# Reordering the tower's layers across batch tiles, and splitting the 351 feature pairs into three equal blocks

A Trainium2 kernel in raw Bass, reviewed for correctness before it was run.

## The reference

~~~python
import numpy as np
import jax
import jax.numpy as jnp
def _softmax(x, axis=-1):
    return jax.nn.softmax(x, axis=axis)
def _gelu(x):
    return jax.nn.gelu(x, approximate=True)
def _silu(x):
    return jax.nn.silu(x)
def _sigmoid(x):
    return jax.nn.sigmoid(x)
def _layernorm(x, axis=-1, eps=1e-05):
    m = jnp.mean(x, axis=axis, keepdims=True)
    v = jnp.var(x, axis=axis, keepdims=True)
    return (x - m) / jnp.sqrt(v + eps)
def _scatter_add(tgt, idx, src, axis=0):
    return tgt.at[idx].add(src)
def _segment_sum(src, seg, n):
    return jax.ops.segment_sum(src, seg, n)
kernel_name = 'mk_dlrm_tower_d1_rec_r8_0fa301'
def setup_inputs(seed: int=0):
    np.random.seed(seed)
    _w = jnp.asarray
    def _rec_inputs():
        import jax
        import jax.numpy as jnp
        _tk = jax.random.key(seed)
        ids = jnp.stack([jax.random.randint(jax.random.fold_in(_tk, 200 + f), (512,), 0, v, jnp.int32) for f, v in enumerate([1250, 125000, 1250, 1250, 1250, 1000, 1250, 1250, 1000, 12500, 12500, 1000, 1250, 1250, 1250, 12500, 12500, 1250, 1000, 1250, 1250, 12500, 1250, 1250, 1000, 12500])], axis=1)
        tbl_0 = 0.05 * jax.random.normal(jax.random.fold_in(_tk, 500 + 0), (1250, 128), jnp.float32)
        tbl_1 = 0.05 * jax.random.normal(jax.random.fold_in(_tk, 500 + 1), (125000, 128), jnp.float32)
        tbl_2 = 0.05 * jax.random.normal(jax.random.fold_in(_tk, 500 + 2), (1250, 128), jnp.float32)
        tbl_3 = 0.05 * jax.random.normal(jax.random.fold_in(_tk, 500 + 3), (1250, 128), jnp.float32)
        tbl_4 = 0.05 * jax.random.normal(jax.random.fold_in(_tk, 500 + 4), (1250, 128), jnp.float32)
        tbl_5 = 0.05 * jax.random.normal(jax.random.fold_in(_tk, 500 + 5), (1000, 128), jnp.float32)
        tbl_6 = 0.05 * jax.random.normal(jax.random.fold_in(_tk, 500 + 6), (1250, 128), jnp.float32)
        tbl_7 = 0.05 * jax.random.normal(jax.random.fold_in(_tk, 500 + 7), (1250, 128), jnp.float32)
        tbl_8 = 0.05 * jax.random.normal(jax.random.fold_in(_tk, 500 + 8), (1000, 128), jnp.float32)
        tbl_9 = 0.05 * jax.random.normal(jax.random.fold_in(_tk, 500 + 9), (12500, 128), jnp.float32)
        tbl_10 = 0.05 * jax.random.normal(jax.random.fold_in(_tk, 500 + 10), (12500, 128), jnp.float32)
        tbl_11 = 0.05 * jax.random.normal(jax.random.fold_in(_tk, 500 + 11), (1000, 128), jnp.float32)
        tbl_12 = 0.05 * jax.random.normal(jax.random.fold_in(_tk, 500 + 12), (1250, 128), jnp.float32)
        tbl_13 = 0.05 * jax.random.normal(jax.random.fold_in(_tk, 500 + 13), (1250, 128), jnp.float32)
        tbl_14 = 0.05 * jax.random.normal(jax.random.fold_in(_tk, 500 + 14), (1250, 128), jnp.float32)
        tbl_15 = 0.05 * jax.random.normal(jax.random.fold_in(_tk, 500 + 15), (12500, 128), jnp.float32)
        tbl_16 = 0.05 * jax.random.normal(jax.random.fold_in(_tk, 500 + 16), (12500, 128), jnp.float32)
        tbl_17 = 0.05 * jax.random.normal(jax.random.fold_in(_tk, 500 + 17), (1250, 128), jnp.float32)
        tbl_18 = 0.05 * jax.random.normal(jax.random.fold_in(_tk, 500 + 18), (1000, 128), jnp.float32)
        tbl_19 = 0.05 * jax.random.normal(jax.random.fold_in(_tk, 500 + 19), (1250, 128), jnp.float32)
        tbl_20 = 0.05 * jax.random.normal(jax.random.fold_in(_tk, 500 + 20), (1250, 128), jnp.float32)
        tbl_21 = 0.05 * jax.random.normal(jax.random.fold_in(_tk, 500 + 21), (12500, 128), jnp.float32)
        tbl_22 = 0.05 * jax.random.normal(jax.random.fold_in(_tk, 500 + 22), (1250, 128), jnp.float32)
        tbl_23 = 0.05 * jax.random.normal(jax.random.fold_in(_tk, 500 + 23), (1250, 128), jnp.float32)
        tbl_24 = 0.05 * jax.random.normal(jax.random.fold_in(_tk, 500 + 24), (1000, 128), jnp.float32)
        tbl_25 = 0.05 * jax.random.normal(jax.random.fold_in(_tk, 500 + 25), (12500, 128), jnp.float32)
        _rk = jax.random.fold_in(_tk, 7)
        r_dense_features = -0.000520686 + 1.00062 * jax.random.normal(jax.random.fold_in(_rk, 101), (512, 128), jnp.float32)
        W_top1 = 0.0405887 * jax.random.normal(jax.random.fold_in(_tk, 801), (607, 512), jnp.float32)
        W_top2 = 0.0441942 * jax.random.normal(jax.random.fold_in(_tk, 802), (512, 256), jnp.float32)
        W_top3 = 0.0625 * jax.random.normal(jax.random.fold_in(_tk, 803), (256, 1), jnp.float32)
        b_top1 = jnp.zeros((512,), jnp.float32)
        b_top2 = jnp.zeros((256,), jnp.float32)
        return (r_dense_features, ids, tbl_0, tbl_1, tbl_2, tbl_3, tbl_4, tbl_5, tbl_6, tbl_7, tbl_8, tbl_9, tbl_10, tbl_11, tbl_12, tbl_13, tbl_14, tbl_15, tbl_16, tbl_17, tbl_18, tbl_19, tbl_20, tbl_21, tbl_22, tbl_23, tbl_24, tbl_25, W_top1, b_top1, W_top2, b_top2, W_top3)
    r_dense_features, ids, tbl_0, tbl_1, tbl_2, tbl_3, tbl_4, tbl_5, tbl_6, tbl_7, tbl_8, tbl_9, tbl_10, tbl_11, tbl_12, tbl_13, tbl_14, tbl_15, tbl_16, tbl_17, tbl_18, tbl_19, tbl_20, tbl_21, tbl_22, tbl_23, tbl_24, tbl_25, W_top1, b_top1, W_top2, b_top2, W_top3 = _rec_inputs()
    def _L0_rec_setup():
        import jax, jax.numpy as jnp
        import numpy as np
        B, F, D = (2048, 26, 128)
        key = jax.random.key(seed)
        k1, k2 = jax.random.split(key)
        dense_features = jax.random.normal(k1, (B, D), dtype=jnp.float32)
        sparse_features = jax.random.normal(k2, (B, F, D), dtype=jnp.float32)
        return {'dense_features': dense_features, 'sparse_features': sparse_features}
    _L0_rec_all = _L0_rec_setup()
    _L0_rec_in = {k: v for k, v in _L0_rec_all.items() if k in ()}
    del _L0_rec_all
    return {'r_dense_features': r_dense_features, 'ids': ids, 'tbl_0': tbl_0, 'tbl_1': tbl_1, 'tbl_2': tbl_2, 'tbl_3': tbl_3, 'tbl_4': tbl_4, 'tbl_5': tbl_5, 'tbl_6': tbl_6, 'tbl_7': tbl_7, 'tbl_8': tbl_8, 'tbl_9': tbl_9, 'tbl_10': tbl_10, 'tbl_11': tbl_11, 'tbl_12': tbl_12, 'tbl_13': tbl_13, 'tbl_14': tbl_14, 'tbl_15': tbl_15, 'tbl_16': tbl_16, 'tbl_17': tbl_17, 'tbl_18': tbl_18, 'tbl_19': tbl_19, 'tbl_20': tbl_20, 'tbl_21': tbl_21, 'tbl_22': tbl_22, 'tbl_23': tbl_23, 'tbl_24': tbl_24, 'tbl_25': tbl_25, 'W_top1': W_top1, 'b_top1': b_top1, 'W_top2': W_top2, 'b_top2': b_top2, 'W_top3': W_top3}
def reference(r_dense_features, ids, tbl_0, tbl_1, tbl_2, tbl_3, tbl_4, tbl_5, tbl_6, tbl_7, tbl_8, tbl_9, tbl_10, tbl_11, tbl_12, tbl_13, tbl_14, tbl_15, tbl_16, tbl_17, tbl_18, tbl_19, tbl_20, tbl_21, tbl_22, tbl_23, tbl_24, tbl_25, W_top1, b_top1, W_top2, b_top2, W_top3):
    import jax
    import jax.numpy as jnp
    def _L0_rec_ref(dense_features, sparse_features):
        import jax, jax.numpy as jnp
        import numpy as np
        B, F, D = (2048, 26, 128)
        combined = jnp.concatenate([dense_features[:, None, :], sparse_features], axis=1)
        interactions = jnp.einsum('bfd,bgd->bfg', combined, combined)
        iu0, iu1 = np.triu_indices(F + 1, k=1)
        interactions_flat = interactions[:, iu0, iu1]
        return jnp.concatenate([dense_features, interactions_flat], axis=1)
    e = jnp.stack([tbl_0[ids[:, 0]], tbl_1[ids[:, 1]], tbl_2[ids[:, 2]], tbl_3[ids[:, 3]], tbl_4[ids[:, 4]], tbl_5[ids[:, 5]], tbl_6[ids[:, 6]], tbl_7[ids[:, 7]], tbl_8[ids[:, 8]], tbl_9[ids[:, 9]], tbl_10[ids[:, 10]], tbl_11[ids[:, 11]], tbl_12[ids[:, 12]], tbl_13[ids[:, 13]], tbl_14[ids[:, 14]], tbl_15[ids[:, 15]], tbl_16[ids[:, 16]], tbl_17[ids[:, 17]], tbl_18[ids[:, 18]], tbl_19[ids[:, 19]], tbl_20[ids[:, 20]], tbl_21[ids[:, 21]], tbl_22[ids[:, 22]], tbl_23[ids[:, 23]], tbl_24[ids[:, 24]], tbl_25[ids[:, 25]]], axis=1)
    z = _L0_rec_ref(r_dense_features, e)
    z = z.reshape(z.shape[0], -1)
    h = jnp.concatenate([z, r_dense_features], axis=1)
    h = jnp.maximum(h @ W_top1 + b_top1, 0.0)
    h = jnp.maximum(h @ W_top2 + b_top2, 0.0)
    y = h @ W_top3
    return y
_drawn_inputs = setup_inputs
def setup_inputs(seed=0):
    import zlib
    import numpy as np
    out = dict(_drawn_inputs(seed))
    spreads = {'b_top1': (0.0, 0.1), 'b_top2': (0.0, 0.1)}
    factors = {}
    for name, (base, spread) in spreads.items():
        noise = np.random.default_rng([zlib.crc32(name.encode()), seed]).standard_normal(out[name].shape)
        drawn = base * np.exp(spread * noise) if base else spread * noise
        out[name] = jnp.asarray(drawn.astype(out[name].dtype))
    for name, factor in factors.items():
        out[name] = (out[name] * factor).astype(out[name].dtype)
    return out
~~~

## The kernel before

This version passed the check below.

~~~python
import concourse.bass as bass
from concourse import mybir
from contextlib import ExitStack
BATCH, DIM = 512, 128
TABLES = 26
FEATURES = TABLES + 1
P = 128
TILES = BATCH // P
HIDDEN1, HIDDEN2 = 512, 256
H1C, H2C = HIDDEN1 // P, HIDDEN2 // P
SLOTS = 34
STAT0, STAT = 2, 32
MOVING = 29
REPEATED = SLOTS - FEATURES
ROWS_OF = {5: 1000, 8: 1000, 11: 1000, 18: 1000, 24: 1000, 0: 1250, 2: 1250}
ONE_HOT = list(ROWS_OF)
GATHERED = [n for n in range(TABLES) if n not in ONE_HOT]
CHUNK = 125
MOST_CHUNKS = max(ROWS_OF.values()) // CHUNK
CLASS_FEATURE = [0] + [1 + n for n in ONE_HOT + GATHERED]
GATHER0 = 1 + len(ONE_HOT)
GROUPS = [list(range(c, min(c + 4, FEATURES))) for c in range(GATHER0, FEATURES, 4)]
FILL = [GROUPS[0:2], GROUPS[2:3], GROUPS[3:4], GROUPS[4:]]
HOT_RING = 6
RECTS = [(2, 27, 1, 5, False), (2, 19, 6, 8, False), (21, 8, 6, 8, True)]
PAIRS = FEATURES * (FEATURES - 1) // 2
PAIR_TILES = [(at, min(P, PAIRS - at)) for at in range(0, PAIRS, P)]
def pair_rows():
    rows = []
    for c0, nc_, k0, nk, _ in RECTS:
        for c in range(c0, c0 + nc_):
            for k in range(k0, k0 + nk):
                i, j = sorted((CLASS_FEATURE[c % FEATURES], CLASS_FEATURE[(c + k) % FEATURES]))
                rows.append(DIM + i * FEATURES - i * (i + 1) // 2 + j - i - 1)
    return rows
def dlrm_tower_kernel(nc, dense, ids, hot_ids, tables, w_dense, w_pairs, b1, w2, b2, w3, out):
    f32, i32, f32r = mybir.dt.float32, mybir.dt.int32, mybir.dt.float32r
    ALU, ACT = mybir.AluOpType, mybir.ActivationFunctionType
    with ExitStack() as ctx:
        def sb(name, shape, dt=f32):
            return ctx.enter_context(nc.sbuf_tensor(name, shape, dt))
        def ps(name, shape):
            return ctx.enter_context(nc.psum_tensor(name, shape, f32))
        def sem(name):
            return ctx.enter_context(nc.semaphore(name))
        ids_sb = sb("ids_sb", [P, TILES, TABLES], i32)
        hot_ids_sb = sb("hot_ids_sb", [CHUNK, len(ONE_HOT), BATCH], i32)
        table = sb("table", [CHUNK, 3, MOST_CHUNKS, DIM])
        table_hi = sb("table_hi", [CHUNK, 2, MOST_CHUNKS, DIM], f32r)
        table_lo = sb("table_lo", [CHUNK, 2, MOST_CHUNKS, DIM], f32r)
        hot = sb("hot", [CHUNK, HOT_RING, BATCH], f32r)
        row_no_int = sb("row_no_int", [CHUNK, 2, MOST_CHUNKS], i32)
        row_no = sb("row_no", [CHUNK, 2, MOST_CHUNKS])
        dense_sb = sb("dense_sb", [P, TILES, DIM])
        rows = sb("rows", [P, 2, len(GATHERED), DIM])
        feat = sb("feat", [DIM, BATCH, SLOTS])
        gram = sb("gram", [P, MOVING, STAT])
        pairs = sb("pairs", [P, PAIRS])
        pairs_t = sb("pairs_t", [P, len(PAIR_TILES), P])
        ident = sb("ident", [P, P])
        w1d = sb("w1d", [P, 2, HIDDEN1])
        w1x = sb("w1x", [P, HIDDEN1])
        w1p = sb("w1p", [P, len(PAIR_TILES), HIDDEN1])
        w2_sb = sb("w2_sb", [P, H1C, HIDDEN2])
        w3_sb = sb("w3_sb", [P, H2C])
        b1_sb = sb("b1_sb", [P, H1C])
        b2_sb = sb("b2_sb", [P, H2C])
        h1 = sb("h1", [P, H1C, P])
        h2 = sb("h2", [P, H2C, P])
        y_sb = sb("y_sb", [1, BATCH])
        rows_ps = ps("rows_ps", [P, 2, 4, P])
        gram_ps = ps("gram_ps", [P, P // 4, STAT])
        pairs_ps = ps("pairs_ps", [P, 4, P])
        dense_ps = ps("dense_ps", [P, TILES, P])
        h2_ps = ps("h2_ps", [P, H2C, 4 * P])
        y_ps = h2_ps[0:1, 0, P:2 * P]
        h1_ps = [dense_ps[:, 0, :], gram_ps[:, 0:4, :].rearrange("p a b -> p (a b)"),
                 gram_ps[:, P // 8:P // 8 + 4, :].rearrange("p a b -> p (a b)"), pairs_ps[:, 0, :]]
        hot_ps = [h2_ps[:, 1, :], pairs_ps[:, :, :].rearrange("p a b -> p (a b)")]
        ids_in, dense_in, w1_in, w2_in = sem("ids_in"), sem("dense_in"), sem("w1_in"), sem("w2_in")
        hot_ids_in = [sem(f"hot_ids_in_{q}") for q in range(len(ONE_HOT))]
        table_in = [sem(f"table_in_{q}") for q in range(len(ONE_HOT))]
        gathered = [[sem(f"gathered_{t}_{g}") for g in range(len(GROUPS))] for t in range(TILES)]
        ident_zero, ident_ready = sem("ident_zero"), sem("ident_ready")
        row_no_int_ready, row_no_ready = sem("row_no_int_ready"), sem("row_no_ready")
        hi_ready, lo_ready, hot_ready, hot_used = sem("hi_ready"), sem("lo_ready"), sem("hot_ready"), sem("hot_used")
        dense_turned, hot_done, hot_feat_ready = sem("dense_turned"), sem("hot_done"), sem("hot_feat_ready")
        w1x_ready = sem("w1x_ready")
        rows_turned, feat_ready = sem("rows_turned"), sem("feat_ready")
        gram_done, gram_ready, packed = sem("gram_done"), sem("gram_ready"), sem("packed")
        pairs_turned, pairs_ready = sem("pairs_turned"), sem("pairs_ready")
        h1_done, h1_even, h1_odd = sem("h1_done"), sem("h1_even"), sem("h1_odd")
        h2_done, h2_even, h2_odd = sem("h2_done"), sem("h2_even"), sem("h2_odd")
        y_done, y_ready, stored = sem("y_done"), sem("y_ready"), sem("stored")
        NG = len(GROUPS)
        def chunks(q):
            return ROWS_OF[ONE_HOT[q]] // CHUNK
        def chunks_before(q):
            return sum(chunks(n) for n in range(q))
        block = ctx.enter_context(nc.Block())
        @block.sync
        def _(sp):
            sp.dma_start(ids_sb[:, :, :], ids.rearrange("(t p) f -> p t f", p=P)).then_inc(ids_in, 16)
            def load_table(q):
                rows_of = tables[ONE_HOT[q]].rearrange("(p k) d -> p k d", p=CHUNK)
                for lo, hi in ((0, 112), (112, CHUNK)):
                    sp.dma_start(table[lo:hi, q % 3, 0:chunks(q), :], rows_of[lo:hi]).then_inc(table_in[q], 16)
                sp.dma_start(hot_ids_sb[:, q, :], hot_ids[q:q + 1, :].partition_broadcast(CHUNK)
                             ).then_inc(hot_ids_in[q], 16)
            load_table(0)
            sp.dma_start(dense_sb[:, :, :], dense.rearrange("(t p) d -> p t d", p=P)).then_inc(dense_in, 16)
            load_table(1)
            load_table(2)
            sp.dma_start(w1d[:, :, :], w_dense.rearrange("(s p) n -> p s n", p=P)).then_inc(w1_in, 16)
            for n, (at, count) in enumerate(PAIR_TILES):
                sp.dma_start(w1p[0:count, n, :], w_pairs[at:at + count, :]).then_inc(w1_in, 16)
            sp.dma_start(b1_sb[:, :], b1).then_inc(w1_in, 16)
            sp.dma_start(w2_sb[:, :, :], w2.rearrange("(c p) n -> p c n", p=P)).then_inc(w2_in, 16)
            sp.dma_start(b2_sb[:, :], b2).then_inc(w2_in, 16)
            sp.dma_start(w3_sb[:, :], w3).then_inc(w2_in, 16)
            for q in range(3, len(ONE_HOT)):
                sp.wait_ge(lo_ready, q - 2)
                load_table(q)
            sp.wait_ge(y_ready, TILES)
            sp.dma_start(out.rearrange("b o -> o b"), y_sb[:, :]).then_inc(stored, 16)
            sp.wait_ge(stored, 16)
        @block.gpsimd
        def _(pool):
            for n, k in enumerate((8, 10)):
                last = nc.gpsimd.iota(row_no_int[:, n, 0:k], pattern=[[1, k]], base=0, channel_multiplier=k)
            last.then_inc(row_no_int_ready, 1)
            pool.wait_ge(ident_zero, 1)
            nc.gpsimd.affine_select(out=ident[:, :], in_=ident[:, :], compare_op=ALU.not_equal, fill=1.0, base=0,
                                    pattern=[[-1, P]], channel_multiplier=1).then_inc(ident_ready, 1)
            pool.wait_ge(ids_in, 16)
            for t in range(TILES):
                for g, group in enumerate(GROUPS):
                    if t >= 2:
                        pool.wait_ge(rows_turned, (t - 2) * NG + g + 1)
                    for c in group:
                        f = CLASS_FEATURE[c]
                        nc.gpsimd.indirect_dma_start(
                            rows[:, t % 2, c - GATHER0, :], None, tables[f - 1],
                            bass.IndirectOffsetOnAxis(ap=ids_sb[:, t, f - 1:f], axis=0),
                        ).then_inc(gathered[t][g], 16)
        @block.tensor
        def _(pe):
            def turn_dense():
                pe.wait_ge(ident_ready, 1)
                pe.wait_ge(dense_in, 16)
                for t in range(TILES):
                    last = nc.tensor.transpose(dense_ps[:, t, :], dense_sb[:, t, :], ident[:, :])
                last.then_inc(dense_turned, 1)
            def hot_products(q):
                if q >= 2:
                    pe.wait_ge(hot_feat_ready, q - 1)
                pe.wait_ge(hi_ready, q + 1)
                pe.wait_ge(lo_ready, q + 1)
                for k in range(chunks(q)):
                    n = chunks_before(q) + k
                    pe.wait_ge(hot_ready, n + 1)
                    nc.tensor.matmul(hot_ps[q % 2], table_hi[:, q % 2, k, :], hot[:, n % HOT_RING, :],
                                     start=k == 0, stop=False)
                    last = nc.tensor.matmul(hot_ps[q % 2], table_lo[:, q % 2, k, :], hot[:, n % HOT_RING, :],
                                            start=False, stop=k == chunks(q) - 1)
                    last.then_inc(hot_used, 1)
            def turn_rows(t, groups):
                for group in groups:
                    g = GROUPS.index(group)
                    n = t * NG + g
                    pe.wait_ge(gathered[t][g], 16 * len(group))
                    if n >= 2:
                        pe.wait_ge(feat_ready, n - 1)
                    for s, c in enumerate(group):
                        last = nc.tensor.transpose(rows_ps[:, n % 2, s, :], rows[:, t % 2, c - GATHER0, :], ident[:, :])
                    last.then_inc(rows_turned, 1)
            def gram_products(t):
                pe.wait_ge(feat_ready, (t + 1) * NG)
                if t == 0:
                    pe.wait_ge(hot_feat_ready, 1 + len(ONE_HOT))
                if t >= 1:
                    pe.wait_ge(gram_ready, t)
                for i in range(P // 4):
                    for j in range(4):
                        b = t * P + 32 * j + i
                        last = nc.tensor.matmul(gram_ps[32 * j:32 * j + STAT, i, 0:MOVING],
                                                feat[:, b, STAT0:STAT0 + STAT], feat[:, b, 0:MOVING],
                                                start=True, stop=True)
                last.then_inc(gram_done, 1)
            def turn_pairs(t):
                pe.wait_ge(packed, t + 1)
                if t >= 1:
                    pe.wait_ge(h1_odd, 2 * t)
                for n, (at, count) in enumerate(PAIR_TILES):
                    last = nc.tensor.transpose(pairs_ps[0:count, n, :], pairs[:, at:at + count], ident[:, :])
                last.then_inc(pairs_turned, 1)
            def layer1_dense(t):
                if t == 0:
                    pe.wait_ge(w1_in, 16 * (2 + len(PAIR_TILES)))
                    pe.wait_ge(w1x_ready, 1)
                    pe.wait_ge(hot_feat_ready, 1)
                pe.wait_ge(gram_ready, t + 1)
                for m in range(H1C - 1):
                    nc.tensor.matmul(h1_ps[m], w1x[:, m * P:(m + 1) * P], feat[:, t * P:(t + 1) * P, 0],
                                     start=True, stop=False)
            def layer1_pairs(t):
                pe.wait_ge(pairs_ready, t + 1)
                for m in range(H1C):
                    if m == H1C - 1:
                        nc.tensor.matmul(h1_ps[m], w1x[:, m * P:(m + 1) * P], feat[:, t * P:(t + 1) * P, 0],
                                         start=True, stop=False)
                    for n, (at, count) in enumerate(PAIR_TILES):
                        last = nc.tensor.matmul(h1_ps[m], w1p[0:count, n, m * P:(m + 1) * P],
                                                pairs_t[0:count, n, :], start=False,
                                                stop=n == len(PAIR_TILES) - 1)
                    last.then_inc(h1_done, 1)
            def layer2(t):
                if t == 0:
                    pe.wait_ge(w2_in, 48)
                if t >= 1:
                    pe.wait_ge(h2_even, t)
                    pe.wait_ge(h2_odd, t)
                    pe.wait_ge(y_ready, t)
                for k in range(H1C):
                    pe.wait_ge(h1_odd if k % 2 else h1_even, 2 * t + k // 2 + 1)
                    for m in range(H2C):
                        last = nc.tensor.matmul(h2_ps[:, m, 0:P], w2_sb[:, k, m * P:(m + 1) * P], h1[:, k, :],
                                                start=k == 0, stop=k == H1C - 1)
                last.then_inc(h2_done, 1)
            def layer3(t):
                for k in range(H2C):
                    pe.wait_ge(h2_odd if k % 2 else h2_even, t + 1)
                    last = nc.tensor.matmul(y_ps, w3_sb[:, k:k + 1], h2[:, k, :],
                                            start=k == 0, stop=k == H2C - 1)
                last.then_inc(y_done, 1)
            turn_dense()
            for q in range(len(ONE_HOT)):
                hot_products(q)
                turn_rows(0, GROUPS[q - 1:q] if q >= 1 else [])
            turn_rows(0, GROUPS[len(ONE_HOT) - 1:])
            for t in range(TILES):
                fill = FILL if t + 1 < TILES else [[]] * len(FILL)
                gram_products(t)
                turn_rows(t + 1, fill[0])
                turn_pairs(t)
                turn_rows(t + 1, fill[1])
                layer1_dense(t)
                layer1_pairs(t)
                turn_rows(t + 1, fill[2])
                layer2(t)
                turn_rows(t + 1, fill[3])
                layer3(t)
        @block.scalar
        def _(act):
            def split_hi(q):
                act.wait_ge(table_in[q], 32)
                if q >= 2:
                    act.wait_ge(hot_used, chunks_before(q - 1))
                    act.wait_ge(lo_ready, q - 1)
                nc.scalar.copy(table_hi[:, q % 2, 0:chunks(q), :], table[:, q % 3, 0:chunks(q), :]
                               ).then_inc(hi_ready, 1)
            def keep_class(c, src):
                if c < REPEATED:
                    nc.scalar.copy(feat[:, :, FEATURES + c], src)
                nc.scalar.copy(feat[:, :, c], src).then_inc(hot_feat_ready, 1)
            def keep_rows(t, groups):
                for group in groups:
                    n = t * NG + GROUPS.index(group)
                    act.wait_ge(rows_turned, n + 1)
                    c0, k = group[0], len(group)
                    own = feat[:, t * P:(t + 1) * P, :]
                    again = min(c0 + k, REPEATED) - c0
                    if again > 0:
                        nc.scalar.copy(own[:, :, FEATURES + c0:FEATURES + c0 + again].rearrange("d b s -> d s b"),
                                       rows_ps[:, n % 2, 0:again, :])
                    nc.scalar.copy(own[:, :, c0:c0 + k].rearrange("d b s -> d s b"),
                                   rows_ps[:, n % 2, 0:k, :]).then_inc(feat_ready, 1)
            split_hi(0)
            act.wait_ge(dense_turned, 1)
            keep_class(0, dense_ps[:, :, :].rearrange("d t b -> d (t b)"))
            split_hi(1)
            for q in range(len(ONE_HOT)):
                act.wait_ge(hot_used, chunks_before(q + 1))
                keep_class(1 + q, hot_ps[q % 2])
                if q + 2 < len(ONE_HOT):
                    split_hi(q + 2)
                keep_rows(0, GROUPS[q - 1:q] if q >= 1 else [])
            keep_rows(0, GROUPS[len(ONE_HOT) - 1:])
            for t in range(TILES):
                fill = FILL if t + 1 < TILES else [[]] * len(FILL)
                keep_rows(t + 1, fill[0])
                keep_rows(t + 1, fill[1])
                if t == 0:
                    act.wait_ge(w1_in, 16 * (2 + len(PAIR_TILES)))
                for m in range(0, H1C, 2):
                    act.wait_ge(h1_done, H1C * t + m + 1)
                    nc.scalar.activation(h1[:, m, :], h1_ps[m], ACT.Relu, bias=b1_sb[:, m:m + 1]
                                         ).then_inc(h1_even, 1)
                keep_rows(t + 1, fill[2])
                act.wait_ge(h2_done, t + 1)
                if t == 0:
                    act.wait_ge(w2_in, 48)
                nc.scalar.activation(h2[:, 0, :], h2_ps[:, 0, 0:P], ACT.Relu, bias=b2_sb[:, 0:1]).then_inc(h2_even, 1)
                keep_rows(t + 1, fill[3])
                act.wait_ge(y_done, t + 1)
                nc.scalar.copy(y_sb[0:1, t * P:(t + 1) * P], y_ps).then_inc(y_ready, 1)
        @block.vector
        def _(dve):
            def split_lo(q):
                dve.wait_ge(hi_ready, q + 1)
                if q >= 2:
                    dve.wait_ge(hot_used, chunks_before(q - 1))
                nc.vector.tensor_tensor(table_lo[:, q % 2, 0:chunks(q), :], table[:, q % 3, 0:chunks(q), :],
                                        table_hi[:, q % 2, 0:chunks(q), :], ALU.subtract).then_inc(lo_ready, 1)
            def make_hot(q):
                dve.wait_ge(hot_ids_in[q], 16)
                for k in range(chunks(q)):
                    n = chunks_before(q) + k
                    if n >= HOT_RING:
                        dve.wait_ge(hot_used, n - HOT_RING + 1)
                    nc.vector.tensor_scalar(hot[:, n % HOT_RING, :], hot_ids_sb[:, q, :],
                                            row_no[:, (8, 10).index(chunks(q)), k:k + 1], None, ALU.is_equal
                                            ).then_inc(hot_ready, 1)
            nc.vector.memset(ident[:, :], 0.0).then_inc(ident_zero, 1)
            dve.wait_ge(row_no_int_ready, 1)
            for n, k in enumerate((8, 10)):
                last = nc.vector.tensor_copy(row_no[:, n, 0:k], row_no_int[:, n, 0:k])
            last.then_inc(row_no_ready, 1)
            dve.wait_ge(row_no_ready, 1)
            for q in range(len(ONE_HOT)):
                split_lo(q)
                make_hot(q)
            dve.wait_ge(w1_in, 16 * (2 + len(PAIR_TILES)))
            nc.vector.tensor_tensor(w1x[:, :], w1d[:, 0, :], w1d[:, 1, :], ALU.add).then_inc(w1x_ready, 1)
            for t in range(TILES):
                dve.wait_ge(gram_done, t + 1)
                nc.vector.transpose(gram[:, :, :], gram_ps[:, :, 0:MOVING].rearrange("p i c -> p c i")
                                    ).then_inc(gram_ready, 1)
                dve.wait_ge(gram_ready, t + 1)
                if t >= 1:
                    dve.wait_ge(pairs_turned, t)
                at = 0
                for c0, cols, k0, dists, mirrored in RECTS:
                    if mirrored:
                        first = STAT * (c0 + k0 - FEATURES) + c0 - STAT0
                    else:
                        first = STAT * c0 + c0 + k0 - STAT0
                    v = gram[:, :, :]
                    src = bass.AP(v.tensor, v.offset + first,
                                  [list(v.ap[0]), [STAT + 1, cols], [STAT if mirrored else 1, dists]])
                    last = nc.vector.tensor_copy(
                        pairs[:, at:at + cols * dists].rearrange("p (c k) -> p c k", c=cols), src)
                    at += cols * dists
                last.then_inc(packed, 1)
                dve.wait_ge(pairs_turned, t + 1)
                for n, (at, count) in enumerate(PAIR_TILES):
                    last = nc.vector.tensor_copy(pairs_t[0:count, n, :], pairs_ps[0:count, n, :])
                last.then_inc(pairs_ready, 1)
                for m in range(1, H1C, 2):
                    dve.wait_ge(h1_done, H1C * t + m + 1)
                    nc.vector.tensor_scalar(h1[:, m, :], h1_ps[m], b1_sb[:, m:m + 1], 0.0, ALU.add, ALU.max
                                            ).then_inc(h1_odd, 1)
                if t == 0:
                    dve.wait_ge(w2_in, 48)
                dve.wait_ge(h2_done, t + 1)
                nc.vector.tensor_scalar(h2[:, 1, :], h2_ps[:, 1, 0:P], b2_sb[:, 1:2], 0.0, ALU.add, ALU.max
                                        ).then_inc(h2_odd, 1)
def kernel(**inputs):
    import numpy as np
    import concourse.bacc as bacc
    from concourse import mybir as mb
    from concourse.bass_utils import run_bass_kernel_spmd
    nc = bacc.Bacc("TRN2", target_bir_lowering=False, num_devices=1)
    arrays = {}
    def given(name, a):
        a = np.ascontiguousarray(a)
        arrays[name] = a
        return nc.dram_tensor(name, a.shape, mb.dt.from_np(a.dtype), kind="ExternalInput").ap()
    w1 = np.asarray(inputs["W_top1"])
    args = [
        given("dense", inputs["r_dense_features"]),
        given("ids", inputs["ids"]),
        given("hot_ids", np.asarray(inputs["ids"]).T[ONE_HOT]),
        [given(f"tbl_{n}", inputs[f"tbl_{n}"]) for n in range(TABLES)],
        given("w_dense", np.concatenate([w1[:DIM], w1[DIM + PAIRS:]])),
        given("w_pairs", w1[pair_rows()]),
        given("b1", np.asarray(inputs["b_top1"]).reshape(H1C, P).T),
        given("w2", inputs["W_top2"]),
        given("b2", np.asarray(inputs["b_top2"]).reshape(H2C, P).T),
        given("w3", np.asarray(inputs["W_top3"]).reshape(H2C, P).T),
    ]
    out = nc.dram_tensor("out", (BATCH, 1), mb.dt.float32, kind="ExternalOutput").ap()
    dlrm_tower_kernel(nc, *args, out)
    done = run_bass_kernel_spmd(nc, [arrays], core_ids=[0])
    return done.results[0]["out"]
~~~

## The change

The change software-pipelines the top layers: layer 2 and layer 3 of tile t-1 now run inside tile t, layer 2 filling the time in which VectorE turns and packs the Gram products, and layer 1's dense part starts as soon as the Gram banks are free. The 351 pairs are cut into three blocks of 117 instead of 128, 128 and 95, so one DMA loads the pair weights and one VectorE copy evacuates the turned pairs. The row transposes of the next tile are regrouped into three fill slots to match the new order.

~~~diff
--- before.py
+++ after.py
@@ -19,13 +19,14 @@
 MOST_CHUNKS = max(ROWS_OF.values()) // CHUNK
 CLASS_FEATURE = [0] + [1 + n for n in ONE_HOT + GATHERED]
 GATHER0 = 1 + len(ONE_HOT)
 GROUPS = [list(range(c, min(c + 4, FEATURES))) for c in range(GATHER0, FEATURES, 4)]
-FILL = [GROUPS[0:2], GROUPS[2:3], GROUPS[3:4], GROUPS[4:]]
+FILL = [GROUPS[0:1], GROUPS[1:3], GROUPS[3:]]
 HOT_RING = 6
 RECTS = [(2, 27, 1, 5, False), (2, 19, 6, 8, False), (21, 8, 6, 8, True)]
 PAIRS = FEATURES * (FEATURES - 1) // 2
-PAIR_TILES = [(at, min(P, PAIRS - at)) for at in range(0, PAIRS, P)]
+PAIR_TILES = 3
+PAIR_ROWS = PAIRS // PAIR_TILES
 def pair_rows():
     rows = []
     for c0, nc_, k0, nk, _ in RECTS:
         for c in range(c0, c0 + nc_):
@@ -55,13 +56,13 @@
         rows = sb("rows", [P, 2, len(GATHERED), DIM])
         feat = sb("feat", [DIM, BATCH, SLOTS])
         gram = sb("gram", [P, MOVING, STAT])
         pairs = sb("pairs", [P, PAIRS])
-        pairs_t = sb("pairs_t", [P, len(PAIR_TILES), P])
+        pairs_t = sb("pairs_t", [PAIR_ROWS, PAIR_TILES, P])
         ident = sb("ident", [P, P])
         w1d = sb("w1d", [P, 2, HIDDEN1])
         w1x = sb("w1x", [P, HIDDEN1])
-        w1p = sb("w1p", [P, len(PAIR_TILES), HIDDEN1])
+        w1p = sb("w1p", [PAIR_ROWS, PAIR_TILES, HIDDEN1])
         w2_sb = sb("w2_sb", [P, H1C, HIDDEN2])
         w3_sb = sb("w3_sb", [P, H2C])
         b1_sb = sb("b1_sb", [P, H1C])
         b2_sb = sb("b2_sb", [P, H2C])
@@ -111,10 +112,9 @@
             sp.dma_start(dense_sb[:, :, :], dense.rearrange("(t p) d -> p t d", p=P)).then_inc(dense_in, 16)
             load_table(1)
             load_table(2)
             sp.dma_start(w1d[:, :, :], w_dense.rearrange("(s p) n -> p s n", p=P)).then_inc(w1_in, 16)
-            for n, (at, count) in enumerate(PAIR_TILES):
-                sp.dma_start(w1p[0:count, n, :], w_pairs[at:at + count, :]).then_inc(w1_in, 16)
+            sp.dma_start(w1p[:, :, :], w_pairs.rearrange("(n p) h -> p n h", p=PAIR_ROWS)).then_inc(w1_in, 16)
             sp.dma_start(b1_sb[:, :], b1).then_inc(w1_in, 16)
             sp.dma_start(w2_sb[:, :, :], w2.rearrange("(c p) n -> p c n", p=P)).then_inc(w2_in, 16)
             sp.dma_start(b2_sb[:, :], b2).then_inc(w2_in, 16)
             sp.dma_start(w3_sb[:, :], w3).then_inc(w2_in, 16)
@@ -178,9 +178,10 @@
                 pe.wait_ge(feat_ready, (t + 1) * NG)
                 if t == 0:
                     pe.wait_ge(hot_feat_ready, 1 + len(ONE_HOT))
                 if t >= 1:
-                    pe.wait_ge(gram_ready, t)
+                    pe.wait_ge(h1_even, 2 * t)
+                    pe.wait_ge(h1_odd, 2 * t)
                 for i in range(P // 4):
                     for j in range(4):
                         b = t * P + 32 * j + i
                         last = nc.tensor.matmul(gram_ps[32 * j:32 * j + STAT, i, 0:MOVING],
@@ -190,14 +191,15 @@
             def turn_pairs(t):
                 pe.wait_ge(packed, t + 1)
                 if t >= 1:
                     pe.wait_ge(h1_odd, 2 * t)
-                for n, (at, count) in enumerate(PAIR_TILES):
-                    last = nc.tensor.transpose(pairs_ps[0:count, n, :], pairs[:, at:at + count], ident[:, :])
+                for n in range(PAIR_TILES):
+                    last = nc.tensor.transpose(pairs_ps[0:PAIR_ROWS, n, :],
+                                               pairs[:, n * PAIR_ROWS:(n + 1) * PAIR_ROWS], ident[:, :])
                 last.then_inc(pairs_turned, 1)
             def layer1_dense(t):
                 if t == 0:
-                    pe.wait_ge(w1_in, 16 * (2 + len(PAIR_TILES)))
+                    pe.wait_ge(w1_in, 48)
                     pe.wait_ge(w1x_ready, 1)
                     pe.wait_ge(hot_feat_ready, 1)
                 pe.wait_ge(gram_ready, t + 1)
                 for m in range(H1C - 1):
@@ -208,12 +210,11 @@
                 for m in range(H1C):
                     if m == H1C - 1:
                         nc.tensor.matmul(h1_ps[m], w1x[:, m * P:(m + 1) * P], feat[:, t * P:(t + 1) * P, 0],
                                          start=True, stop=False)
-                    for n, (at, count) in enumerate(PAIR_TILES):
-                        last = nc.tensor.matmul(h1_ps[m], w1p[0:count, n, m * P:(m + 1) * P],
-                                                pairs_t[0:count, n, :], start=False,
-                                                stop=n == len(PAIR_TILES) - 1)
+                    for n in range(PAIR_TILES):
+                        last = nc.tensor.matmul(h1_ps[m], w1p[:, n, m * P:(m + 1) * P], pairs_t[:, n, :],
+                                                start=False, stop=n == PAIR_TILES - 1)
                     last.then_inc(h1_done, 1)
             def layer2(t):
                 if t == 0:
                     pe.wait_ge(w2_in, 48)
@@ -240,17 +241,20 @@
             turn_rows(0, GROUPS[len(ONE_HOT) - 1:])
             for t in range(TILES):
                 fill = FILL if t + 1 < TILES else [[]] * len(FILL)
                 gram_products(t)
+                if t >= 1:
+                    layer2(t - 1)
+                layer1_dense(t)
                 turn_rows(t + 1, fill[0])
                 turn_pairs(t)
+                if t >= 1:
+                    layer3(t - 1)
                 turn_rows(t + 1, fill[1])
-                layer1_dense(t)
                 layer1_pairs(t)
                 turn_rows(t + 1, fill[2])
-                layer2(t)
-                turn_rows(t + 1, fill[3])
-                layer3(t)
+            layer2(TILES - 1)
+            layer3(TILES - 1)
         @block.scalar
         def _(act):
             def split_hi(q):
                 act.wait_ge(table_in[q], 32)
@@ -274,8 +278,22 @@
                         nc.scalar.copy(own[:, :, FEATURES + c0:FEATURES + c0 + again].rearrange("d b s -> d s b"),
                                        rows_ps[:, n % 2, 0:again, :])
                     nc.scalar.copy(own[:, :, c0:c0 + k].rearrange("d b s -> d s b"),
                                    rows_ps[:, n % 2, 0:k, :]).then_inc(feat_ready, 1)
+            def relu1_even(t):
+                if t == 0:
+                    act.wait_ge(w1_in, 48)
+                for m in range(0, H1C, 2):
+                    act.wait_ge(h1_done, H1C * t + m + 1)
+                    nc.scalar.activation(h1[:, m, :], h1_ps[m], ACT.Relu, bias=b1_sb[:, m:m + 1]).then_inc(h1_even, 1)
+            def relu2_even(t):
+                if t == 0:
+                    act.wait_ge(w2_in, 48)
+                act.wait_ge(h2_done, t + 1)
+                nc.scalar.activation(h2[:, 0, :], h2_ps[:, 0, 0:P], ACT.Relu, bias=b2_sb[:, 0:1]).then_inc(h2_even, 1)
+            def keep_y(t):
+                act.wait_ge(y_done, t + 1)
+                nc.scalar.copy(y_sb[0:1, t * P:(t + 1) * P], y_ps).then_inc(y_ready, 1)
             split_hi(0)
             act.wait_ge(dense_turned, 1)
             keep_class(0, dense_ps[:, :, :].rearrange("d t b -> d (t b)"))
             split_hi(1)
@@ -287,24 +305,18 @@
                 keep_rows(0, GROUPS[q - 1:q] if q >= 1 else [])
             keep_rows(0, GROUPS[len(ONE_HOT) - 1:])
             for t in range(TILES):
                 fill = FILL if t + 1 < TILES else [[]] * len(FILL)
+                if t >= 1:
+                    relu2_even(t - 1)
                 keep_rows(t + 1, fill[0])
+                if t >= 1:
+                    keep_y(t - 1)
                 keep_rows(t + 1, fill[1])
-                if t == 0:
-                    act.wait_ge(w1_in, 16 * (2 + len(PAIR_TILES)))
-                for m in range(0, H1C, 2):
-                    act.wait_ge(h1_done, H1C * t + m + 1)
-                    nc.scalar.activation(h1[:, m, :], h1_ps[m], ACT.Relu, bias=b1_sb[:, m:m + 1]
-                                         ).then_inc(h1_even, 1)
+                relu1_even(t)
                 keep_rows(t + 1, fill[2])
-                act.wait_ge(h2_done, t + 1)
-                if t == 0:
-                    act.wait_ge(w2_in, 48)
-                nc.scalar.activation(h2[:, 0, :], h2_ps[:, 0, 0:P], ACT.Relu, bias=b2_sb[:, 0:1]).then_inc(h2_even, 1)
-                keep_rows(t + 1, fill[3])
-                act.wait_ge(y_done, t + 1)
-                nc.scalar.copy(y_sb[0:1, t * P:(t + 1) * P], y_ps).then_inc(y_ready, 1)
+            relu2_even(TILES - 1)
+            keep_y(TILES - 1)
         @block.vector
         def _(dve):
             def split_lo(q):
                 dve.wait_ge(hi_ready, q + 1)
@@ -320,8 +332,14 @@
                         dve.wait_ge(hot_used, n - HOT_RING + 1)
                     nc.vector.tensor_scalar(hot[:, n % HOT_RING, :], hot_ids_sb[:, q, :],
                                             row_no[:, (8, 10).index(chunks(q)), k:k + 1], None, ALU.is_equal
                                             ).then_inc(hot_ready, 1)
+            def relu2_odd(t):
+                if t == 0:
+                    dve.wait_ge(w2_in, 48)
+                dve.wait_ge(h2_done, t + 1)
+                nc.vector.tensor_scalar(h2[:, 1, :], h2_ps[:, 1, 0:P], b2_sb[:, 1:2], 0.0, ALU.add, ALU.max
+                                        ).then_inc(h2_odd, 1)
             nc.vector.memset(ident[:, :], 0.0).then_inc(ident_zero, 1)
             dve.wait_ge(row_no_int_ready, 1)
             for n, k in enumerate((8, 10)):
                 last = nc.vector.tensor_copy(row_no[:, n, 0:k], row_no_int[:, n, 0:k])
@@ -329,9 +347,9 @@
             dve.wait_ge(row_no_ready, 1)
             for q in range(len(ONE_HOT)):
                 split_lo(q)
                 make_hot(q)
-            dve.wait_ge(w1_in, 16 * (2 + len(PAIR_TILES)))
+            dve.wait_ge(w1_in, 48)
             nc.vector.tensor_tensor(w1x[:, :], w1d[:, 0, :], w1d[:, 1, :], ALU.add).then_inc(w1x_ready, 1)
             for t in range(TILES):
                 dve.wait_ge(gram_done, t + 1)
                 nc.vector.transpose(gram[:, :, :], gram_ps[:, :, 0:MOVING].rearrange("p i c -> p c i")
@@ -351,21 +369,17 @@
                     last = nc.vector.tensor_copy(
                         pairs[:, at:at + cols * dists].rearrange("p (c k) -> p c k", c=cols), src)
                     at += cols * dists
                 last.then_inc(packed, 1)
+                if t >= 1:
+                    relu2_odd(t - 1)
                 dve.wait_ge(pairs_turned, t + 1)
-                for n, (at, count) in enumerate(PAIR_TILES):
-                    last = nc.vector.tensor_copy(pairs_t[0:count, n, :], pairs_ps[0:count, n, :])
-                last.then_inc(pairs_ready, 1)
+                nc.vector.tensor_copy(pairs_t[:, :, :], pairs_ps[0:PAIR_ROWS, 0:PAIR_TILES, :]).then_inc(pairs_ready, 1)
                 for m in range(1, H1C, 2):
                     dve.wait_ge(h1_done, H1C * t + m + 1)
                     nc.vector.tensor_scalar(h1[:, m, :], h1_ps[m], b1_sb[:, m:m + 1], 0.0, ALU.add, ALU.max
                                             ).then_inc(h1_odd, 1)
-                if t == 0:
-                    dve.wait_ge(w2_in, 48)
-                dve.wait_ge(h2_done, t + 1)
-                nc.vector.tensor_scalar(h2[:, 1, :], h2_ps[:, 1, 0:P], b2_sb[:, 1:2], 0.0, ALU.add, ALU.max
-                                        ).then_inc(h2_odd, 1)
+            relu2_odd(TILES - 1)
 def kernel(**inputs):
     import numpy as np
     import concourse.bacc as bacc
     from concourse import mybir as mb
~~~

## The check

The check is the build for the chip, then a run in the instruction-level simulator with its race detector on. The run must end, and the outputs must be finite and agree with the reference within bounds. The ways it can end:

A. it passes
B. a data race: two accesses to the same memory (SBUF, PSUM or DRAM) that nothing orders, a PSUM bank conflict among them
C. a semaphore race: a wait that different increments can meet, or an increment or clear that is not ordered with a wait and can change what the wait sees
D. deadlock or hang: instructions wait on each other for ever, whether the build finds the cycle, the simulator stops, or the run times out
E. NaN or inf turns up in an output or on the way
F. wrong values: finite, but they differ from the reference by more than the check allows
G. a read of memory that was never written or still holds another tile's data, or an access out of bounds
H. the build refuses the kernel: no space, an operand or instruction that the hardware rules do not allow, or a check of the builder such as low-precision accumulation
I. the chip stops the program with an error

## The review, before the run

The risk lies in the shared PSUM banks and in the new order of waits across PE, ScalarE and VectorE.

**Gram banks.** `gram_ps` holds the Gram products and then `h1_ps[1]` and `h1_ps[2]`. VectorE's transpose reads it, and `layer1_dense(t)` overwrites it only after `pe.wait_ge(gram_ready, t + 1)`. VectorE reads m=1 and ScalarE reads m=2. `gram_products(t)` now waits `h1_even` and `h1_odd` at `2 * t`. Each semaphore gains two per tile, so both banks are drained. The same `h1_even` wait protects `dense_ps`, which is `h1_ps[0]`. The old `gram_ready` wait alone would no longer suffice, and it was replaced.

**Open accumulation groups.** `layer1_dense` leaves three groups open in `dense_ps` and the two Gram banks. Before `layer1_pairs`, PE writes only `rows_ps`, `pairs_ps` and `y_ps`, all in other banks, so no `start=True` clears their bits. The fourth group, in `pairs_ps`, opens after `pairs_ready`.

**pairs_ps.** `turn_pairs(t)` waits `h1_odd >= 2 * t`, which covers VectorE's m=3 read of the previous tile. The m=3 matmul waits `pairs_ready`.

**h2_ps and y_ps.** These share a bank. `layer2(s)` waits `h2_even`, `h2_odd` and `y_ready` at s. `layer3(s)` waits `h2_even >= s + 1` before writing `y_ps`, so ScalarE has left that bank. VectorE reads the other bank. The earlier use as `hot_ps[0]` is closed by `hot_feat_ready >= 8` in `gram_products(0)`.

**SBUF reuse.**
- `h1`: both relu engines wait on `h2_done` for tile t-1 before they rewrite it in tile t.
- `h2`: `relu2_*(t)` waits for `layer2(t)`, which follows `layer3(t-1)` on PE and its `y_ready`.
- `pairs_t`: VectorE waits `h1_done` up to `4t + 4` before the next copy.
- `pairs` and `gram`: the `pairs_turned` waits are kept.

**Deadlock trace, tile t >= 1.**
1. PE runs Gram(t), `layer2(t-1)`, `layer1_dense(t)`, G0, `turn_pairs(t)`, `layer3(t-1)`, G1–G2, `layer1_pairs(t)`, G3–G4.
2. ScalarE runs `relu2_even(t-1)`, keep G0, `keep_y(t-1)`, keep G1–G2, `relu1_even(t)`, keep G3–G4. This matches PE's order.
3. VectorE increments `packed` before `relu2_odd(t-1)`, so `turn_pairs` is not held. `h2_done` for t-1 comes earlier on PE.
4. Row ring: G2 needs G0 kept, which precedes `keep_y`. G3 and G4 need G1 and G2 kept, both before `relu1_even`. `rows_turned` keeps its order, so Pool's waits still hold.

Gram(t) needs `feat_ready >= 5(t+1)`. FILL covers 1 + 2 + 2 = 5 groups, all kept in iteration t-1. The epilogue `layer2(3)`, `layer3(3)`, `relu2_*` and `keep_y(3)` brings `y_ready` to 4. At t=0 nothing waits on a previous tile, and `w1x` is made before VectorE's first Gram wait.

**Counts.** `w1_in` now has three DMAs (`w1d`, `w1p`, `b1`), which give 48, and all three waiters use 48. `w2_in` is still 48. Each other semaphore the change touches has one incrementing engine.

**Shapes and layout.** 351 = 3 × 117. The rearrange `"(n p) h -> p n h"` puts weight row `n*117+p` at partition p, block n. `turn_pairs` puts pair column `n*117+p` in the same place. The contraction runs over 117 fully written partitions. The copy reads `pairs_ps[0:117, 0:3, :]`, exactly what the transposes wrote and within one bank. No use of the old list form of `PAIR_TILES` remains.

**Numerics.** The products are the same in fp32, with only the summation blocks regrouped.

The least trusted place is the `h2_ps`/`y_ps` bank now that `layer3(t-1)` sits late in tile t. The `y_ready` and `h2_even` waits close it.

Chances: A 93%, B 2%, C 1%, D 1.5%, E 0.3%, F 1%, G 0.5%, H 0.5%, I 0.2%.

Forecast: A

## The result

The version passed the check.

## Why

The pass and the code agree. Each shared place below that the new order disturbs is covered by a wait.

**The Gram banks.** `gram_ps` also holds `h1_ps[1]` and `h1_ps[2]`. In the old order PE ran `layer2(t-1)` before `gram_products(t)`, and layer 2's waits on `h1_even` and `h1_odd` reached `2 * t`. They had therefore already proved those banks read. The change moves `layer2(t-1)` behind the Gram products, so that proof would come too late. The new lines `pe.wait_ge(h1_even, 2 * t)` and `pe.wait_ge(h1_odd, 2 * t)` bring it forward. Each semaphore gains two per tile, so `2 * t` means that tile t-1 is finished. The `h1_even` wait also covers `dense_ps`, which `layer1_dense(t)` overwrites. With `gram_ready` in their place, nothing in the code would keep PE from writing the bank of `h1_ps[1]` while VectorE was still reading it. ScalarE's reads of `h1_ps[0]` and `h1_ps[2]` also stand, in its program, before the last `keep_rows` that the `feat_ready` wait of `gram_products(t)` needs.

**Groups left open.** `layer1_dense(t)` now starts three accumulations that stay open across row transposes, `turn_pairs(t)` and `layer3(t-1)`. The Trainium skill, "PSUM — Partial Sum Buffer", says that a first matmul clears the written-bits over its whole 2 KiB bank in the quadrants it touches. The eight banks are two each for `rows_ps`, `gram_ps` and `h2_ps`, and one each for `pairs_ps` and `dense_ps`. The interposed writes go to `rows_ps`, `pairs_ps` and `h2_ps`, so they clear nothing in the open groups. The fourth group shares `pairs_ps` and opens only after `pairs_ready`. Opening it in `layer1_dense` as well would have put it in the bank that `turn_pairs` writes next.

**The h2 and y bank.** `layer3(t-1)` waits for `h2_even` at t, which follows ScalarE's read of the same bank. `layer2(t)` waits for `y_ready` at t, which follows `keep_y(t-1)`.

**Order of waits.** VectorE increments `packed` before `relu2_odd(t-1)`, and that precedes the `h1_done` waits. On PE, `turn_pairs(t)` comes first, then `layer3(t-1)`, then `layer1_pairs(t)`. Had `relu2_odd(t-1)` stood after the layer-1 ReLU loop, PE in `layer3(t-1)` would wait for `h2_odd` while VectorE waited for `h1_done` from the later `layer1_pairs(t)`. That is a deadlock.

ScalarE has a like limit. The turn of G2 has n = 5(t+1)+2 and needs `feat_ready` at 5(t+1)+1, so G0 must be kept. Had `relu1_even(t)` stood before `keep_rows(t + 1, fill[0])`, PE would wait on ScalarE at G2, ahead of `layer1_pairs(t)`, and ScalarE would wait for `h1_done` from `layer1_pairs(t)`. Neither variant was run.

**Counts and shapes.** `w1_in` now has three DMAs, and 48 is their total. A remaining wait for the old total of 80 would never be met. The blocks obey 351 = 3 × 117. Weight row n·117+p and pair column n·117+p meet at partition p of block n, and the single copy reads only the 117 partitions and three blocks just written.

No run with a wait left out is shown, so the evidence does not settle which waits are strictly needed. No timing is shown either, so any gain in speed is open.

## On a chip

The simulator pass does not show the chip's own engine timing. By the Trainium skill, "PSUM — Partial Sum Buffer", two engines in one bank and quadrant at once raise an error and can return wrong data, and a cleared open group gives wrong sums without an error. From the code, the semaphores rather than timing keep these accesses apart, but no run on a chip is shown.

## The review in hindsight

The review was right. The deciding step was its remark on the Gram banks: "The old `gram_ready` wait alone would no longer suffice, and it was replaced." It had also checked the new thresholds against two increments per tile. Its deadlock trace set the three engines side by side in code order, and its paragraph on open accumulation groups listed the tensors that PE writes between their start and `layer1_pairs`.

It could have said why the old wait had been enough, namely that layer 2 used to precede the next Gram products on PE and carried the missing order. It also named the `h2_ps`/`y_ps` bank as least trusted. The Gram banks had the better claim, since there an ordering that came for free had vanished and had to be written out again.

## What to carry to other kernels

When a stage is moved later in an engine's program, list the waits that it carried for the work behind it. Each one that protected a shared buffer must be restated before the next writer, as `gram_products` does here, unless another wait there is shown to cover it. When an accumulation group stays open across other PE work, check the bank of every write in between. Then set the engines' programs side by side and confirm that the increments each wait needs do not themselves stand behind that wait, and that totals such as 48 are 16 times the number of DMAs.
